# A change to a kernel

A Trainium2 kernel in raw Bass. Each change is traced through the code before it is run; then its result is given, and at the end why.

## The inputs

From the reference program:

~~~python
kernel_name = 'mk_early_fusion_d1_tok_img1024_r4_c20d71'
~~~

The reference program's inputs, by name, type and shape:

~~~text
x: float32 [64, 3, 112, 112]
txt: float32 [64, 32, 256]
L0_tok_W1: float32 [768, 256]
L0_tok_b1: float32 [256]
L0_tok_W2: float32 [256, 256]
L0_tok_b2: float32 [256]
L0_attn_w_attn: float32 [768, 256]
L0_attn_w_proj: float32 [256, 256]
L0_ffn_ln1_w: float32 [256]
L0_ffn_ln1_b: float32 [256]
L0_ffn_ln2_w: float32 [256]
L0_ffn_ln2_b: float32 [256]
L0_ffn_attn_gate_w: float32 [256, 8]
L0_ffn_q_w: float32 [8, 256, 128]
L0_ffn_q_b: float32 [8, 128]
L0_ffn_k_w: float32 [256, 128]
L0_ffn_k_b: float32 [128]
L0_ffn_v_w: float32 [256, 128]
L0_ffn_v_b: float32 [128]
L0_ffn_o_w: float32 [8, 128, 256]
L0_ffn_o_b: float32 [8, 256]
L0_ffn_rel_table: float32 [129, 128]
L0_ffn_ff_gate_w: float32 [256, 16]
L0_ffn_ff_w1: float32 [16, 256, 128]
L0_ffn_ff_b1: float32 [16, 128]
L0_ffn_ff_w2: float32 [16, 128, 256]
L0_ffn_ff_b2: float32 [16, 256]
~~~

## The kernel

This version passes the check below. Parts that the changes do not touch are left out, as marked.

~~~python
from contextlib import ExitStack
from itertools import islice
import concourse.bass as bass
from concourse import mybir
F32 = mybir.dt.float32
BF16 = mybir.dt.bfloat16
ALU = mybir.AluOpType
ACT = mybir.ActivationFunctionType
AX = mybir.AxisListType
NSEQ, NPATCH, NTEXT = 64, 49, 32
T = NPATCH + NTEXT
D = 256
DC = D // 128
PATCH = 3 * 16 * 16
PC = PATCH // 128
NB = 4
G = NSEQ // NB
GT = NB * T
GP = NB * NPATCH
NT = 3
TT = GT // NT
# ... lines 22 to 26 left out
RW = 2 * T - 1
KW = T + RW
# ... lines 29 to 35 stand in the diff
        self.sem, self.per = handle, per
    def at(self, g, n):
        return g * self.per + n
def build(nc, A, out):
    ctx = ExitStack()
    with ctx:
        def sb(name, shape, dt=F32):
            return ctx.enter_context(nc.sbuf_tensor(name, shape, dt))
        def bank(name):
            return ctx.enter_context(nc.psum_tensor(name, [128, 512], F32))
        def signal(name, per=1):
            return Signal(ctx.enter_context(nc.semaphore(name)), per)
        tok_w1 = sb("tok_w1", [128, PC, D])
        tok_w2 = sb("tok_w2", [128, DC, D])
# ... lines 50 to 52 left out
        wqkv = sb("wqkv", [128, DC, 3 * D])
        wproj = sb("wproj", [128, DC, D])
        ln1 = sb("ln1", [128, 2, DC])
        ln2 = sb("ln2", [128, 2, DC])
# ... lines 57 to 63 left out
        moa_ow = sb("moa_ow", [128, EA, D])
        moa_ob = sb("moa_ob", [EA, D])
        rel = sb("rel", [128, NREL])
        ff_gw = sb("ff_gw", [128, DC, EF])
        ff_w1 = sb("ff_w1", [128, DC, EF, FH])
        ff_b1 = sb("ff_b1", [128, EF])
        ff_w2 = sb("ff_w2", [128, EF, D])
        ff_b2 = sb("ff_b2", [3 * EF, D])
        ident = sb("ident", [128, 128])
# ... lines 73 to 76 left out
        neg_half = sb("neg_half", [TT, NT])
        xT = sb("xT", [128, PC, GP])
        tanh_t = sb("tanh_t", [128, DC, GP])
        pre_t = sb("pre_t", [128, DC, GP])
        h1T = tanh_t
        hT = sb("hT", [128, DC, NB, T])
        h_res = sb("h_res", [TT, NT, D])
        pad = sb("pad", [TT, 1])
        stats = sb("stats", [TT, NT, 6])
        meanvar = sb("meanvar", [TT, NT, 2])
# ... lines 87 to 92 stand in the diff
        s1max = sb("s1max", [T, 2, NH])
        p1T = sb("p1T", [T, NH, T])
        y_rec = sb("y_rec", [T, NH])
        yT = sb("yT", [128, DC, GT])
        src = sb("src", [TT, NT, D])
        qeT = sb("qeT", [128, EA, GT])
# ... lines 99 to 102 left out
        lg = sb("lg", [TT, NT * EF])
        one1 = sb("one1", [TT, NT * EF])
        one2 = sb("one2", [TT, NT * EF])
        tmp = sb("tmp", [TT, NT * EF])
        lg2 = sb("lg2", [TT, NT * EF])
# ... lines 108 to 116 left out
        gates1T = sb("gates1T", [EA, GT])
# ... lines 118 to 125 left out
        moa_x = sb("moa_x", [TT, NT, D])
# ... lines 127 to 129 left out
        gparts = sb("gparts", [TT, NT, 3, EF])
        y1 = ctxT[0:T].rearrange("p e t -> p (e t)")[:, 0:NB * D].rearrange("p (b d) -> p b d", b=NB)
        sel32 = sr[0:3 * EF].rearrange("p b e t -> p (b e t)")[:, 0:EF * FH]
        base = sb("base", [TT, NT, D])
        xn2T = sb("xn2T", [128, DC, GT])
        g2T = sb("g2T", [3 * EF, GT])
        g2Tb = sb("g2Tb", [3 * EF, GT], BF16)
# ... lines 137 to 140 left out
        pa = [bank(f"pa{i}") for i in range(4)]
        p_up = bank("p_up")
        p_gate = bank("p_gate")
        p_acc = [bank(f"p_acc{i}") for i in range(2)]
# ... lines 145 to 158 left out
        qk_ps = signal("qk_ps", 4)
# ... lines 160 to 177 left out
        g2T_ps = signal("g2T_ps")
# ... lines 179 to 183 left out
        nT_act = signal("nT_act", 2)
# ... lines 185 to 199 left out
        g2T_act = signal("g2T_act")
        relu_act = signal("relu_act", EF)
        acc_act = signal("acc_act", DC)
        a_step = signal("a_step", 0)
# ... lines 204 to 210 stand in the diff
        res_dve = signal("res_dve", 2)
        v2_dve = signal("v2_dve")
        lg_dve = signal("lg_dve", 2)
# ... lines 214 to 219 left out
        moa_dve = signal("moa_dve", 2)
        gparts_dve = signal("gparts_dve")
        hid_dve = signal("hid_dve", EF)
        out_dve = signal("out_dve", 2)
# ... lines 224 to 228 left out
        EARLY = [(tok_w1, "tok_w1"), (tok_w2, "tok_w2"), (tok_b1, "tok_b1"), (tok_b2, "tok_b2"), (ident, "ident"),
                 (wqkv, "wqkv"), (parity, "parity"), (alibi, "alibi"), (wproj, "wproj")]
        LATE = [(ln1, "ln1"), (ln2, "ln2"), (moa_gw, "moa_gw"), (moa_qw, "moa_qw"), (moa_qb, "moa_qb"),
                (moa_kw, "moa_kw"), (moa_kb, "moa_kb"), (moa_vw, "moa_vw"), (moa_ow, "moa_ow"),
                (moa_ob, "moa_ob"), (rel, "rel"), (rank, "rank"), (ff_gw, "ff_gw"), (ff_w1, "ff_w1"),
# ... lines 234 to 242 left out
        def _(sp):
# ... lines 244 to 249 left out
            sp.dma_start(hT[:, 0, :, NPATCH:T], A["txt"][0, :, 0]).then_inc(txt_in.sem, 16)
            sp.dma_start(hT[:, 1, :, NPATCH:T], A["txt"][0, :, 1]).then_inc(txt_in.sem, 16)
# ... lines 252 to 256 left out
            def body(g, do_b, do_next):
                if do_next:
# ... lines 259 to 261 left out
                    for c in range(DC):
                        sp.dma_start(hT[:, c, :, NPATCH:T], A["txt"][g + 1, :, c]).then_inc(txt_in.sem, 16)
# ... lines 264 to 272 left out
            sp.wait_ge(out_free.sem, 16 * (G + 1))
            sp.wait_ge(rel_out.sem, 16 * NB * G)
# ... lines 275 to 284 stand in the diff
                pe.wait_ge(x_in.sem, x_in.at(g, 16))
                for m in range(DC):
                    for c in range(PC):
                        last = mm(pa[m][:, 0:GP], tok_w1[:, c, m * 128:(m + 1) * 128], xT[:, c, :],
                                  start=(c == 0), stop=(c == PC - 1))
                    last.then_inc(u_ps.sem, 1)
            def embeddings(g):
# ... lines 292 to 298 stand in the diff
                pe.wait_ge(txt_in.sem, txt_in.at(g, 16 * DC))
                pe.wait_ge(hT_act.sem, hT_act.at(g, DC))
                flat = hT[:, :, :, :].rearrange("p c b t -> p c (b t)")
                for t in range(NT):
                    for m in range(DC):
                        last = nc.tensor.transpose(pa[t // 2][0:TT, (t % 2) * D + m * 128:(t % 2) * D + (m + 1) * 128],
                                                   flat[:, m, t * TT:(t + 1) * TT], ident[:, :])
# ... lines 306 to 321 stand in the diff
                        last = mm(pa[b][0:T, 0:D], nT[:, c, b * T:(b + 1) * T], wqkv[:, c, 2 * D:3 * D],
                                  start=(c == 0), stop=(c == DC - 1))
                    last.then_inc(v_ps.sem, 1)
            def body(g, do_b, do_next):
                left = iter(UNITS if do_b else [])
                gb = g - 1
                def fill(n):
                    nonlocal left, gb
                    for kind, e in islice(left, n):
                        if kind == "up":
                            if e == 0:
                                pe.wait_ge(xn2T_act.sem, xn2T_act.at(gb, 2))
                                pe.wait_ge(g2T_act.sem, g2T_act.at(gb, 1))
                            if e:
                                pe.wait_ge(hid_dve.sem, hid_dve.at(gb, e))
                            mm(p_gate[:, 0:GT], sel[:, e, :], g2Tb[:, :], start=True, stop=True)
                            if e:
                                pe.wait_ge(relu_act.sem, relu_act.at(gb, e))
                            for c in range(DC):
                                last = mm(p_up[:, 0:GT], ff_w1[:, c, e, :], xn2T[:, c, :],
                                          start=(c == 0), stop=(c == DC - 1))
                            last.then_inc(up_ps.sem, 1)
                        else:
                            pe.wait_ge(hid_dve.sem, hid_dve.at(gb, e + 1))
                            for m in range(DC):
                                mm(p_acc[m][:, 0:GT], ff_w2[:, e, m * 128:(m + 1) * 128], hid[:, e % 2, :],
                                   start=(e == 0), stop=False)
                            if e == EF - 1:
# ... lines 350 to 355 stand in the diff
                    pe.wait_ge(acc_act.sem, acc_act.at(gb, DC))
                    for t in range(NT):
                        dst = (p_up, p_up, p_gate)[t][0:TT, (t % 2) * D:(t % 2 + 1) * D]
                        for m in range(DC):
                            last = nc.tensor.transpose(dst[:, m * 128:(m + 1) * 128],
                                                       moeT[:, m, t * TT:(t + 1) * TT], ident[:, :])
                        if t:
                            last.then_inc(out_ps.sem, 1)
                def s1_scores(b):
# ... lines 365 to 370 left out
                    for i in range(HR):
                        for r in range(4):
                            c, par = i // 2, i % 2
                            rows = slice(32 * r, 32 * r + 32)
                            last = mm(pa[r][0:T, i * T:(i + 1) * T], qT[rows, c, par, b * T:(b + 1) * T],
                                      kT[rows, c, b * T:(b + 1) * T], start=True, stop=True,
                                      tile_position=(32 * r, 0))
                    last.then_inc(s1_ps.sem, 1)
                def p1_transposes(b):
# ... lines 380 to 384 left out
                    for j in range(NH):
                        last = nc.tensor.transpose(pa[j // 6][0:T, (j % 6) * T:(j % 6 + 1) * T],
                                                   s1[:, b % 2, j, :], ident[0:T, 0:T])
                        if j in (5, 11, NH - 1):
                            last.then_inc(p1T_ps.sem, 1)
                def y1_product(b):
                    for j in range(NH):
# ... lines 392 to 397 left out
                        last = mm(pa[3][0:T, head * (HD1 + 1):(head + 1) * (HD1 + 1)], p1T[:, j, :],
                                  v_aug[:, b, head, :], start=True, stop=True)
# ... lines 400 to 419 stand in the diff
                        last = nc.tensor.transpose(pa[m][:, b * T:(b + 1) * T], y1[:, b, m * 128:(m + 1) * 128],
                                                   ident[0:T, 0:T])
                    last.then_inc(yT_ps.sem, 1)
                fill(1)
                pe.wait_ge(yT_act.sem, yT_act.at(g, DC))
                for t in range(NT):
                    for c in range(DC):
                        last = mm(pa[2 + t // 2][0:TT, (t % 2) * D:(t % 2 + 1) * D], yT[:, c, t * TT:(t + 1) * TT],
# ... lines 428 to 436 stand in the diff
                if not do_b:
                    pe.wait_ge(w_late.sem, W_LATE)
                    pe.wait_ge(const_done.sem, 2)
                for b in range(NB):
                    for c in range(DC):
                        last = mm(pa[0][0:T, b * EA:(b + 1) * EA], nT[:, c, b * T:(b + 1) * T], moa_gw[:, c, :],
                                  start=(c == 0), stop=(c == DC - 1))
                last.then_inc(lg1_ps.sem, 1)
                for c in range(DC):
                    last = mm(pa[1][:, 0:GT], moa_kw[:, c, :], nT[:, c, :], start=(c == 0), stop=(c == DC - 1))
                last.then_inc(k2_ps.sem, 1)
                for b in range(NB):
                    for c in range(DC):
                        last = mm(pa[2][0:T, b * HD:(b + 1) * HD], nT[:, c, b * T:(b + 1) * T], moa_vw[:, c, :],
                                  start=(c == 0), stop=(c == DC - 1))
                last.then_inc(v2_ps.sem, 1)
                for e in range(EA):
                    i = (e + 3) % 4
                    if e == 1:
                        pe.wait_ge(lg_dve.sem, lg_dve.at(g, 1))
# ... lines 457 to 479 left out
                def p2_transposes(b):
                    pe.wait_ge(p2_pool.sem, p2_pool.at(g, b + 1))
                    for i in range(2):
                        if b == 0:
                            pe.wait_ge(sr_act.sem, sr_act.at(g, 2 * (NB - 1) + i + 1))
                        for j in range(4):
                            last = nc.tensor.transpose(pa[i][0:T, j * T:(j + 1) * T], sr[:, b, 4 * i + j, 0:T],
                                                       ident[0:T, 0:T])
                        last.then_inc(p2T_ps.sem, 1)
                def ctx_product(b):
                    for i in range(2):
# ... lines 491 to 497 left out
                        mm(pa[2 + i][:, 0:4 * T], v2[:, b, :],
# ... lines 499 to 502 left out
                fill(3)
                for b in range(NB):
                    fill(1)
                    p2_transposes(b)
                    fill(1)
# ... lines 508 to 510 left out
                for b in range(NB):
                    last = mm(pa[1][0:EA, b * T:(b + 1) * T], gates1[:, b, :], ident[0:T, 0:T], start=True, stop=True)
                last.then_inc(g1T_ps.sem, 1)
# ... lines 514 to 555 stand in the diff
            patches(0)
# ... lines 557 to 563 stand in the diff
            A_ = nc.scalar.activation
            def hidden(g):
                for m in range(DC):
                    act.wait_ge(u_ps.sem, u_ps.at(g, m + 1))
                    A_(tanh_t[:, m, :], pa[m][:, 0:GP], ACT.Tanh, bias=tok_b1h[:, m:m + 1], scale=0.5)
                    A_(pre_t[:, m, :], pa[m][:, 0:GP], ACT.Identity, bias=tok_b1[:, m:m + 1]).then_inc(u_act.sem, 1)
# ... lines 570 to 584 stand in the diff
                    else:
                        last = A_(kT[:, i - 2, :], pa[i][:, 0:GT], ACT.Copy)
                    last.then_inc(qk_act.sem, 1)
            def values(g):
                for n, b in enumerate((2, 3, 0, 1)):
                    act.wait_ge(v_ps.sem, v_ps.at(g, n + 1))
                    A_(v_aug[:, b, :, 0:HD1], pa[b][0:T, 0:D].rearrange("p (h d) -> p h d", h=NH),
                       ACT.Copy).then_inc(v_act.sem, 1)
            def body(g, do_b, do_next):
                left = iter(UNITS if do_b else [])
                gb = g - 1
                def fill(n):
                    nonlocal left, gb
                    for kind, e in islice(left, n):
                        if kind == "up":
                            act.wait_ge(up_ps.sem, up_ps.at(gb, e + 1))
                            A_(relu_t[:, e % 2, :], p_up[:, 0:GT], ACT.Relu, bias=ff_b1[:, e:e + 1]).then_inc(relu_act.sem, 1)
                def b_end():
                    if do_b:
                        for m in range(DC):
                            act.wait_ge(acc_ps.sem, acc_ps.at(gb, m + 1))
                            A_(moeT[:, m, :], p_acc[m][:, 0:GT], ACT.Copy).then_inc(acc_act.sem, 1)
                def store():
                    if do_b:
                        act.wait_ge(out_dve.sem, out_dve.at(gb, 2))
                        act.dma_start(out[gb], out_t[:, :, :]).then_inc(out_free.sem, 16)
                def s1_soft(b):
                    act.wait_ge(s1_sub.sem, s1_sub.at(g, b + 1))
                    A_(s1[:, b % 2], s1[:, b % 2], ACT.Exp).then_inc(s1_exp.sem, 1)
                def p1_out(b):
                    for i in range(3):
                        act.wait_ge(p1T_ps.sem, p1T_ps.at(g, 3 * b + i + 1))
                        n = (6, 6, NH - 12)[i]
                        A_(p1T[:, 6 * i:6 * i + n, :], pa[i][0:T, 0:n * T].rearrange("p (h t) -> p h t", h=n),
# ... lines 619 to 641 stand in the diff
                        act.wait_ge(w_late.sem, W_LATE)
                    A_(nT[:, m, :], pa[m][:, 0:GT], ACT.Identity, scale=ln1[:, 0, m:m + 1],
                       bias=ln1[:, 1, m:m + 1]).then_inc(xnT_act.sem, 1)
                fill(1)
                act.wait_ge(k2_ps.sem, k2_ps.at(g, 1))
                A_(krel[:, :, 0:T], pa[1][:, 0:GT].rearrange("p (b t) -> p b t", b=NB), ACT.Identity,
                   bias=moa_kb[:, 0:1]).then_inc(k2_act.sem, 1)
                for e in range(EA):
                    act.wait_ge(qe_ps.sem, qe_ps.at(g, e + 1))
                    A_(qeT[:, e, :], pa[(e + 3) % 4][:, 0:GT], ACT.Identity, scale=HD ** -0.5,
                       bias=moa_qb[:, e:e + 1]).then_inc(qe_act.sem, 1)
                def s2_out(b):
                    for i in range(2):
                        act.wait_ge(sr_ps.sem, sr_ps.at(g, 4 * b + i + 1))
                        A_(sr[:, b, 2 * i:2 * i + 2, :],
                           pa[i][0:T, 0:2 * KW].rearrange("p (e k) -> p e k", e=2), ACT.Copy).then_inc(sr_act.sem, 1)
                def s2_soft(b):
                    act.wait_ge(s2_sub.sem, s2_sub.at(g, b + 1))
                    A_(sr[:, b, :, 0:T], sr[:, b, :, 0:T], ACT.Exp).then_inc(s2_exp.sem, 1)
                def p2_out(b):
                    for i in range(2):
                        act.wait_ge(p2T_ps.sem, p2T_ps.at(g, 2 * b + i + 1))
                        A_(p2T[:, 4 * i:4 * i + 4, :], pa[i][0:T, 0:4 * T].rearrange("p (e t) -> p e t", e=4),
                           ACT.Copy).then_inc(p2T_act.sem, 1)
                def ctx_out(b):
                    act.wait_ge(ctx_ps.sem, ctx_ps.at(g, 2 * b + 1))
                    A_(ctxT[:, 0:4, b * T:(b + 1) * T], pa[2][:, 0:4 * T].rearrange("p (e t) -> p e t", e=4),
                       ACT.Copy).then_inc(ctx_act.sem, 1)
                s2_out(0)
                act.wait_ge(gdiff_dve.sem, gdiff_dve.at(g, 1))
                A_(gexp[0:T, 0:NB], gdiff[0:T, 0:NB], ACT.Exp).then_inc(gexp_act.sem, 1)
# ... lines 673 to 675 left out
                fill(3)
                for b in range(NB):
                    fill(1)
# ... lines 679 to 681 left out
                    fill(1)
                    ctx_out(b)
                act.wait_ge(g1T_ps.sem, g1T_ps.at(g, 1))
# ... lines 685 to 703 stand in the diff
                    values(g + 1)
                else:
                    gb = g
                    left = iter(UNITS)
                    gates2_out()
                    fill(2 * EF)
                    b_end()
                    store()
            act.wait_ge(w_early.sem, W_EARLY)
            act.wait_ge(const_done.sem, 1)
# ... lines 714 to 720 stand in the diff
        def _(pool):
            nc.gpsimd.memset(neg_half[:, :], -0.5).then_inc(pool_const.sem, 1)
            nc.gpsimd.memset(v_aug[:, :, :, HD1:HD1 + 1], 1.0).then_inc(pool_const.sem, 1)
            def power(g, n):
                pool.wait_ge(var_dve.sem, var_dve.at(g, n))
                nc.gpsimd.tensor_tensor(rstd[:, :], vareps[:, :], neg_half[:, :], ALU.pow).then_inc(rstd_pool.sem, 1)
            def body(g, do_b, do_next):
# ... lines 728 to 732 left out
                power(g, 2)
                power(g, 3)
                def s2_sum(b):
                    pool.wait_ge(relb_in[b].sem, relb_in[b].at(g, 16))
                    nc.gpsimd.tensor_tensor(sr[:, b, :, 0:T], sr[:, b, :, 0:T], relb[:, b],
                                            ALU.add).then_inc(s2_add.sem, 1)
# ... lines 739 to 750 left out
                for b in range(1, NB):
                    s2_sum(b)
# ... lines 753 to 761 stand in the diff
        @block.vector
        def _(dve):
# ... lines 764 to 766 left out
            steps = [0]
            def step(g, ins):
# ... lines 769 to 775 stand in the diff
                V.memset(pad[:, :], 0.0)
                for t in range(NT):
# ... lines 778 to 783 stand in the diff
                                           ALU.subtract, ALU.mult)
                if done is None:
                    step(g, last)
                else:
                    last.then_inc(done.sem, 1)
            def hidden(g):
                for m in range(DC):
                    dve.wait_ge(u_act.sem, u_act.at(g, m + 1))
                    V.scalar_tensor_tensor(h1T[:, m, :], tanh_t[:, m, :], 1.0, pre_t[:, m, :], ALU.add,
# ... lines 793 to 801 stand in the diff
                gb = g - 1
                def fill(n):
                    nonlocal left, gb
                    for kind, e in islice(left, n):
                        if kind == "up":
                            dve.wait_ge(relu_act.sem, relu_act.at(gb, e + 1))
                            V.tensor_tensor(hid[:, e % 2, :], relu_t[:, e % 2, :], p_gate[:, 0:GT],
                                            ALU.mult).then_inc(hid_dve.sem, 1)
                def b_end():
                    if do_b:
                        dve.wait_ge(out_ps.sem, out_ps.at(gb, 1))
                        dve.wait_ge(out_free.sem, out_free.at(gb, 16))
                        V.tensor_tensor(out_t[:, 0:2, :], base[:, 0:2, :], p_up[0:TT, :].rearrange("p (t d) -> p t d", t=2),
                                        ALU.add).then_inc(out_dve.sem, 1)
                        dve.wait_ge(out_ps.sem, out_ps.at(gb, 2))
                        V.tensor_tensor(out_t[:, 2, :], base[:, 2, :], p_gate[0:TT, 0:D], ALU.add).then_inc(out_dve.sem, 1)
                def two_best(P, n, E, k):
# ... lines 819 to 823 left out
                    for logits, top, one in ((lg, top1, one1), (lg2, top2, one2)):
                        step(g, V.tensor_reduce(top[0:P, 0:n], v(logits), AX.X, ALU.max))
                        step(g, V.tensor_tensor(v(tmp), v(logits), wide(top), ALU.is_equal))
                        step(g, V.tensor_tensor(v(tmp), v(tmp), ranks, ALU.mult))
# ... lines 828 to 834 left out
                def gate_values(P, n, E, k, target, done):
# ... lines 836 to 840 left out
                    step(g, V.tensor_scalar(gone[0:P, 0:n], gexp[0:P, 0:n], 1.0, None, ALU.add))
                    step(g, V.reciprocal(g1[0:P, 0:n], gone[0:P, 0:n]))
                    V.tensor_tensor(g2[0:P, 0:n], g1[0:P, 0:n], gexp[0:P, 0:n], ALU.mult)
                    step(g, V.tensor_tensor(v(one1), v(one1), wide(g1), ALU.mult))
                    step(g, V.tensor_tensor(v(one2), v(one2), wide(g2), ALU.mult))
                    last = V.tensor_tensor(target, v(one1), v(one2), ALU.add)
                    if done is None:
                        step(g, last)
                    else:
                        last.then_inc(done.sem, 1)
                def s1_bias(b):
                    dve.wait_ge(s1_ps.sem, s1_ps.at(g, b + 1))
                    if b >= 2 or do_b:
                        dve.wait_ge(p1T_ps.sem, p1T_ps.at(g, 3 * (b - 1)))
                    for r in range(4):
                        last = V.tensor_tensor(s1[:, b % 2, HR * r:HR * r + HR, :],
                                               pa[r][0:T, 0:HR * T].rearrange("p (h t) -> p h t", h=HR),
                                               alibi[:, HR * r * T:HR * (r + 1) * T].rearrange("p (h t) -> p h t", h=HR),
                                               ALU.add)
# ... lines 860 to 862 left out
                def y1_out(b):
                    dve.wait_ge(y1_ps.sem, y1_ps.at(g, b + 1))
                    y = pa[3][0:T, 0:NH * (HD1 + 1)].rearrange("p (h d) -> p h d", h=NH)
                    step(g, V.reciprocal(y_rec[:, :], y[:, :, HD1]))
# ... lines 867 to 879 stand in the diff
                    V.tensor_scalar(moa_qb[:, :], moa_qb[:, :], HD ** -0.5, None, ALU.mult)
                    for b in range(NB):
                        V.tensor_copy(krel[:, b, T + T - 1 - MAXP:T + T + MAXP], rel[:, :])
                        V.tensor_copy(krel[:, b, T:T + T - 1 - MAXP], rel[:, 0:1].broadcast_to((128, T - 1 - MAXP)))
# ... lines 884 to 893 stand in the diff
                    dve.wait_ge(out_free.sem, out_free.at(gb, 16))
# ... lines 895 to 901 stand in the diff
                dve.wait_ge(v2_ps.sem, v2_ps.at(g, 1))
                V.tensor_tensor(v2[:, :, :], pa[2][0:T, :].rearrange("p (b d) -> p b d", b=NB),
                                moa_vb[:, :].unsqueeze(1).broadcast_to((T, NB, HD)), ALU.add).then_inc(v2_dve.sem, 1)
                dve.wait_ge(lg_dve.sem, lg_dve.at(g, 1))
# ... lines 906 to 914 left out
                def s2_factor(b):
                    dve.wait_ge(s2_exp.sem, s2_exp.at(g, b + 1))
                    step(g, V.tensor_reduce(s2sum[:, b, :], sr[:, b, :, 0:T], AX.X, ALU.add))
                    step(g, V.reciprocal(s2rec[:, b, :], s2sum[:, b, :]))
# ... lines 919 to 932 left out
                fill(3)
                for b in range(NB):
                    fill(1)
                    if b + 1 < NB:
                        s2_factor(b + 1)
                    if b + 2 < NB:
# ... lines 939 to 965 stand in the diff
                step(g, V.tensor_copy(ghi[:, :, :], gates2[:, :, :]))
                V.tensor_copy(gparts[:, :, 0, :], ghi[:, :, :])
                step(g, V.tensor_tensor(gates2[:, :, :], gates2[:, :, :], ghi[:, :, :], ALU.subtract))
                step(g, V.tensor_copy(gmid[:, :, :], gates2[:, :, :]))
                V.tensor_copy(gparts[:, :, 1, :], gmid[:, :, :])
                V.tensor_tensor(gparts[:, :, 2, :], gates2[:, :, :], gmid[:, :, :],
                                ALU.subtract).then_inc(gparts_dve.sem, 1)
                if do_next:
                    assert steps[0] == FIRST_STEPS + BODY_STEPS, steps[0]
                else:
                    gb = g
                    left = iter(UNITS)
                    fill(2 * EF)
                    b_end()
# ... lines 980 to 986 stand in the diff
           L0_ffn_ln1_b, L0_ffn_ln2_w, L0_ffn_ln2_b, L0_ffn_attn_gate_w, L0_ffn_q_w, L0_ffn_q_b, L0_ffn_k_w,
           L0_ffn_k_b, L0_ffn_v_w, L0_ffn_v_b, L0_ffn_o_w, L0_ffn_o_b, L0_ffn_rel_table, L0_ffn_ff_gate_w,
# ... lines 989 to 992 left out
    def rows(a, *shape):
# ... lines 994 to 996 left out
    patches = np.asarray(x).reshape(NSEQ, 3, 7, 16, 7, 16).transpose(0, 2, 4, 1, 3, 5).reshape(G, GP, PC, 128)
    text = np.asarray(txt).reshape(G, NB, NTEXT, DC, 128)
    arrays = {
        "x": patches.transpose(0, 3, 2, 1),
        "txt": text.transpose(0, 4, 3, 1, 2),
        "tok_w1": rows(L0_tok_W1), "tok_w2": rows(L0_tok_W2),
        "tok_b1": rows(L0_tok_b1), "tok_b2": rows(L0_tok_b2),
        "wqkv": rows(np.asarray(L0_attn_w_attn).T), "wproj": rows(np.asarray(L0_attn_w_proj).T),
        "ln1": np.stack([rows(L0_ffn_ln1_w), rows(L0_ffn_ln1_b)], 1),
        "ln2": np.stack([rows(L0_ffn_ln2_w), rows(L0_ffn_ln2_b)], 1),
        "moa_gw": rows(L0_ffn_attn_gate_w),
        "moa_qw": np.asarray(L0_ffn_q_w).reshape(EA, DC, 128, HD).transpose(2, 1, 0, 3),
        "moa_qb": np.asarray(L0_ffn_q_b).T,
        "moa_kw": rows(L0_ffn_k_w), "moa_kb": np.asarray(L0_ffn_k_b).reshape(HD, 1),
        "moa_vw": rows(L0_ffn_v_w), "moa_vb": np.asarray(L0_ffn_v_b).reshape(1, HD),
# ... lines 1012 to 1040 left out
~~~

## The check

Each version is built for the chip and then run in the instruction-level simulator with its race detector on. The run must end, and the outputs must be finite and agree with the reference within bounds. A version can fail by a data race, a semaphore race, a deadlock, NaN or inf, wrong values, a read of memory that it has not written, or a refusal by the build. The simulator fills memory that was never written with NaN and refuses most reads of bytes that still belong to an earlier tile.

## Change 1, to the kernel above

~~~diff
--- before.py
+++ after.py
@@ -29,7 +29,7 @@
 EF, FH = 16, 128
 EPS = 1e-5
 BIG = 1e30
-FIRST_STEPS, BODY_STEPS = 2, 56
+FIRST_STEPS, BODY_STEPS = 2, 55
 UNITS = [("up", 0)] + [u for e in range(1, EF) for u in (("up", e), ("down", e - 1))] + [("down", EF - 1)]
 class Signal:
     def __init__(self, handle, per):
@@ -87,6 +87,8 @@
         vareps = sb("vareps", [TT, NT])
         rstd = sb("rstd", [TT, NT])
         normed = sb("normed", [TT, NT, D])
+        h_new = sb("h_new", [TT, NT, D])
+        normed1 = sb("normed1", [TT, NT, D])
         nT = sb("nT", [128, DC, GT])
         v_aug = sb("v_aug", [T, NB, NH, HD1 + 1])
         s1 = sb("s1", [T, 2, NH, T])
@@ -204,7 +206,8 @@
         h1_dve = signal("h1_dve", DC)
         hres_dve = signal("hres_dve", 2)
         var_dve = signal("var_dve", 4)
-        norm_dve = signal("norm_dve", 3)
+        norm1_dve = signal("norm1_dve")
+        norm_dve = signal("norm_dve", 2)
         s1_max = signal("s1_max", NB)
         s1_add = signal("s1_add", NB)
         y1_dve = signal("y1_dve", NB)
@@ -275,10 +278,10 @@
         @block.tensor
         def _(pe):
             mm = nc.tensor.matmul
-            def transpose_tiles(source, rows):
+            def transpose_tiles(source, banks):
                 for m in range(DC):
                     for t in range(NT):
-                        last = nc.tensor.transpose(pa[rows + m][:, t * TT:(t + 1) * TT],
+                        last = nc.tensor.transpose(banks[m][:, t * TT:(t + 1) * TT],
                                                    source[:, t, m * 128:(m + 1) * 128], ident[0:TT, 0:TT])
                     yield last
             def patches(g):
@@ -292,7 +295,7 @@
                 pe.wait_ge(h1_dve.sem, h1_dve.at(g, DC))
                 for m in range(DC):
                     for c in range(DC):
-                        last = mm(pa[2 + m][:, 0:GP], tok_w2[:, c, m * 128:(m + 1) * 128], h1T[:, c, :],
+                        last = mm(pa[m][:, 0:GP], tok_w2[:, c, m * 128:(m + 1) * 128], h1T[:, c, :],
                                   start=(c == 0), stop=(c == DC - 1))
                     last.then_inc(emb_ps.sem, 1)
             def token_major(g):
@@ -306,16 +309,16 @@
                     if t:
                         last.then_inc(htok_ps.sem, 1)
             def normed_tokens(g):
-                pe.wait_ge(norm_dve.sem, norm_dve.at(g, 1))
-                for last in transpose_tiles(normed, 0):
+                pe.wait_ge(norm1_dve.sem, norm1_dve.at(g, 1))
+                for last in transpose_tiles(normed1, pa[0:2]):
                     last.then_inc(nT_ps.sem, 1)
-            def queries_keys_values(g):
-                pe.wait_ge(nT_act.sem, nT_act.at(g, 2))
-                for i in (2, 3, 0, 1):
+            def queries_keys(g, chunks):
+                for i in chunks:
                     for c in range(DC):
                         last = mm(pa[i][:, 0:GT], wqkv[:, c, i * 128:(i + 1) * 128], nT[:, c, :],
                                   start=(c == 0), stop=(c == DC - 1))
                     last.then_inc(qk_ps.sem, 1)
+            def values(g):
                 for n, b in enumerate((2, 3, 0, 1)):
                     pe.wait_ge(qk_act.sem, qk_act.at(g, n + 1))
                     for c in range(DC):
@@ -350,6 +353,12 @@
                                 for m in range(DC):
                                     mm(p_acc[m][:, 0:GT], ff_b2[:, m * 128:(m + 1) * 128], g2T[:, :],
                                        start=False, stop=True).then_inc(acc_ps.sem, 1)
+                def gates_transposed(gb):
+                    pe.wait_ge(gparts_dve.sem, gparts_dve.at(gb, 1))
+                    for t in range(NT):
+                        last = mm(p_acc[1][0:3 * EF, t * TT:(t + 1) * TT], gparts[:, t].rearrange("p k e -> p (k e)"),
+                                  ident[0:TT, 0:TT], start=True, stop=True)
+                    last.then_inc(g2T_ps.sem, 1)
                 def b_end():
                     if not do_b:
                         return
@@ -400,20 +409,17 @@
                     last.then_inc(y1_ps.sem, 1)
                 s1_scores(0)
                 if do_b:
-                    pe.wait_ge(gparts_dve.sem, gparts_dve.at(gb, 1))
-                    for t in range(NT):
-                        last = mm(p_up[0:3 * EF, t * TT:(t + 1) * TT], gparts[:, t].rearrange("p k e -> p (k e)"),
-                                  ident[0:TT, 0:TT], start=True, stop=True)
-                    last.then_inc(g2T_ps.sem, 1)
+                    gates_transposed(gb)
+                fill(1)
                 s1_scores(1)
-                for b in range(NB):
-                    fill(1)
+                fill(1)
+                for b in range(NB):
                     p1_transposes(b)
                     fill(1)
                     y1_product(b)
                     if b + 2 < NB:
                         s1_scores(b + 2)
-                fill(1)
+                    fill(1)
                 pe.wait_ge(y1_dve.sem, y1_dve.at(g, NB))
                 for m in range(DC):
                     for b in range(NB):
@@ -428,9 +434,9 @@
                                   wproj[:, c, :], start=(c == 0), stop=(c == DC - 1))
                     if t:
                         last.then_inc(proj_ps.sem, 1)
-                fill(8)
-                pe.wait_ge(norm_dve.sem, norm_dve.at(g, 2))
-                for last in transpose_tiles(normed, 0):
+                fill(7)
+                pe.wait_ge(norm_dve.sem, norm_dve.at(g, 1))
+                for last in transpose_tiles(normed, pa[0:2]):
                     last.then_inc(xnT_ps.sem, 1)
                 fill(1)
                 pe.wait_ge(xnT_act.sem, xnT_act.at(g, 2))
@@ -514,42 +520,48 @@
                 pe.wait_ge(ctx_act.sem, ctx_act.at(g, NB))
                 pe.wait_ge(ctx_dve.sem, ctx_dve.at(g, NB))
                 pe.wait_ge(g1T_act.sem, g1T_act.at(g, 1))
-                for t in range(NT):
+                if do_next:
+                    patches(g + 1)
+                def moa_output(t):
                     dst = pa[2 + t // 2][0:TT, (t % 2) * D:(t % 2 + 1) * D]
                     for e in range(EA):
                         mm(dst, ctxT[:, e, t * TT:(t + 1) * TT], moa_ow[:, e, :], start=(e == 0), stop=False)
                     last = mm(dst, gates1T[:, t * TT:(t + 1) * TT], moa_ob[:, :], start=False, stop=True)
                     if t:
                         last.then_inc(moa_ps.sem, 1)
-                if do_next:
-                    patches(g + 1)
+                moa_output(0)
+                if do_next:
+                    embeddings(g + 1)
+                moa_output(1)
+                if do_next:
+                    token_major(g + 1)
+                moa_output(2)
                 fill(2 * EF)
-                if do_next:
-                    embeddings(g + 1)
                 b_end()
                 if do_next:
-                    token_major(g + 1)
-                pe.wait_ge(norm_dve.sem, norm_dve.at(g, 3))
-                for last in transpose_tiles(normed, 2):
+                    normed_tokens(g + 1)
+                    pe.wait_ge(moa_dve.sem, moa_dve.at(g, 2))
+                    pe.wait_ge(nT_act.sem, nT_act.at(g + 1, 2))
+                    queries_keys(g + 1, (2, 3))
+                pe.wait_ge(norm_dve.sem, norm_dve.at(g, 2))
+                if do_b:
+                    pe.wait_ge(out_dve.sem, out_dve.at(gb, 2))
+                for last in transpose_tiles(normed, (p_up, p_gate)):
                     last.then_inc(xn2T_ps.sem, 1)
+                if do_next:
+                    queries_keys(g + 1, (0, 1))
                 pe.wait_ge(xn2T_act.sem, xn2T_act.at(g, 2))
                 for t in range(NT):
                     for c in range(DC):
-                        last = mm(pa[2][0:TT, t * EF:(t + 1) * EF], xn2T[:, c, t * TT:(t + 1) * TT], ff_gw[:, c, :],
+                        last = mm(p_acc[0][0:TT, t * EF:(t + 1) * EF], xn2T[:, c, t * TT:(t + 1) * TT], ff_gw[:, c, :],
                                   start=(c == 0), stop=(c == DC - 1))
                 last.then_inc(lg2_ps.sem, 1)
                 if do_next:
-                    normed_tokens(g + 1)
-                    pe.wait_ge(lg_dve.sem, lg_dve.at(g, 2))
-                    queries_keys_values(g + 1)
+                    values(g + 1)
                 else:
                     gb = g
                     left = iter(UNITS)
-                    pe.wait_ge(gparts_dve.sem, gparts_dve.at(gb, 1))
-                    for t in range(NT):
-                        last = mm(p_up[0:3 * EF, t * TT:(t + 1) * TT], gparts[:, t].rearrange("p k e -> p (k e)"),
-                                  ident[0:TT, 0:TT], start=True, stop=True)
-                    last.then_inc(g2T_ps.sem, 1)
+                    gates_transposed(gb)
                     fill(2 * EF)
                     b_end()
             pe.wait_ge(w_early.sem, W_EARLY)
@@ -557,7 +569,9 @@
             embeddings(0)
             token_major(0)
             normed_tokens(0)
-            queries_keys_values(0)
+            pe.wait_ge(nT_act.sem, nT_act.at(0, 2))
+            queries_keys(0, (2, 3, 0, 1))
+            values(0)
             loop(pe, body)
         @block.scalar
         def _(act):
@@ -570,15 +584,15 @@
             def embedded(g):
                 for m in range(DC):
                     act.wait_ge(emb_ps.sem, emb_ps.at(g, m + 1))
-                    A_(hT[:, m, :, 0:NPATCH], pa[2 + m][:, 0:GP].rearrange("p (b t) -> p b t", b=NB), ACT.Identity,
+                    A_(hT[:, m, :, 0:NPATCH], pa[m][:, 0:GP].rearrange("p (b t) -> p b t", b=NB), ACT.Identity,
                        bias=tok_b2[:, m:m + 1], scale=0.5).then_inc(hT_act.sem, 1)
             def normed_tokens(g):
                 for m in range(DC):
                     act.wait_ge(nT_ps.sem, nT_ps.at(g, m + 1))
                     A_(nT[:, m, :], pa[m][:, 0:GT], ACT.Copy).then_inc(nT_act.sem, 1)
-            def queries_keys(g):
-                for n, i in enumerate((2, 3, 0, 1)):
-                    act.wait_ge(qk_ps.sem, qk_ps.at(g, n + 1))
+            def queries_keys(g, first, chunks):
+                for n, i in enumerate(chunks):
+                    act.wait_ge(qk_ps.sem, qk_ps.at(g, first + n))
                     if i < 2:
                         for par in range(2):
                             last = A_(qT[:, i, par, :], pa[i][:, 0:GT], ACT.Copy, scale=parity[:, par:par + 1])
@@ -619,23 +633,24 @@
                            ACT.Copy).then_inc(p1T_act.sem, 1)
                 def gates2_out():
                     act.wait_ge(g2T_ps.sem, g2T_ps.at(gb, 1))
-                    A_(g2T[:, :], p_up[0:3 * EF, 0:GT], ACT.Copy)
-                    A_(g2Tb[:, :], p_up[0:3 * EF, 0:GT], ACT.Copy).then_inc(g2T_act.sem, 1)
+                    A_(g2T[:, :], p_acc[1][0:3 * EF, 0:GT], ACT.Copy)
+                    A_(g2Tb[:, :], p_acc[1][0:3 * EF, 0:GT], ACT.Copy).then_inc(g2T_act.sem, 1)
                 if do_b:
                     gates2_out()
                 s1_soft(0)
-                for b in range(NB):
-                    fill(1)
+                fill(1)
+                fill(1)
+                for b in range(NB):
                     p1_out(b)
+                    fill(1)
                     if b + 1 < NB:
                         s1_soft(b + 1)
                     fill(1)
-                fill(1)
                 for m in range(DC):
                     act.wait_ge(yT_ps.sem, yT_ps.at(g, m + 1))
                     A_(yT[:, m, :], pa[m][:, 0:GT], ACT.Copy).then_inc(yT_act.sem, 1)
                 fill(1)
-                fill(8)
+                fill(7)
                 for m in range(DC):
                     act.wait_ge(xnT_ps.sem, xnT_ps.at(g, m + 1))
                     if not do_b:
@@ -685,19 +700,19 @@
                 A_(gates1T[:, :], pa[1][0:EA, 0:GT], ACT.Copy).then_inc(g1T_act.sem, 1)
                 if do_next:
                     hidden(g + 1)
+                    embedded(g + 1)
                 fill(2 * EF)
                 b_end()
                 if do_next:
-                    embedded(g + 1)
+                    normed_tokens(g + 1)
+                    queries_keys(g + 1, 1, (2, 3))
                 for m in range(DC):
                     act.wait_ge(xn2T_ps.sem, xn2T_ps.at(g, m + 1))
-                    A_(xn2T[:, m, :], pa[2 + m][:, 0:GT], ACT.Identity, scale=ln2[:, 0, m:m + 1],
+                    A_(xn2T[:, m, :], (p_up, p_gate)[m][:, 0:GT], ACT.Identity, scale=ln2[:, 0, m:m + 1],
                        bias=ln2[:, 1, m:m + 1]).then_inc(xn2T_act.sem, 1)
-                if do_next:
-                    normed_tokens(g + 1)
                 store()
                 if do_next:
-                    queries_keys(g + 1)
+                    queries_keys(g + 1, 3, (0, 1))
                 act.wait_ge(gdiff_dve.sem, gdiff_dve.at(g, 2))
                 A_(gexp[:, 0:NT], gdiff[:, 0:NT], ACT.Exp).then_inc(gexp_act.sem, 1)
                 if do_next:
@@ -714,7 +729,7 @@
             hidden(0)
             embedded(0)
             normed_tokens(0)
-            queries_keys(0)
+            queries_keys(0, 1, (2, 3, 0, 1))
             values(0)
             loop(act, body)
         @block.gpsimd
@@ -753,9 +768,9 @@
                     p2_scale(b - 1)
                     s2_less_max(b)
                 p2_scale(NB - 1)
-                power(g, 4)
-                if do_next:
-                    power(g + 1, 1)
+                if do_next:
+                    power(g, 4)
+                power(g, 5)
             pool.wait_ge(pool_const.sem, 2)
             power(0, 1)
             loop(pool, body)
@@ -769,7 +784,7 @@
                 steps[0] += 1
                 ins.then_inc(a_step.sem, 1)
                 dve.wait_ge(a_step.sem, g * BODY_STEPS + steps[0])
-            def normalise(g, source, target, n, done):
+            def normalise(g, source, target, n, done, meanwhile=None):
                 for t in range(NT):
                     last = V.bn_stats(stats[:, t, :], source[:, t, :])
                 step(g, last)
@@ -778,6 +793,8 @@
                     last = V.bn_aggr(meanvar[:, t, :], stats[:, t, :])
                 step(g, last)
                 V.tensor_scalar(vareps[:, :], meanvar[:, :, 1], EPS, None, ALU.add).then_inc(var_dve.sem, 1)
+                if meanwhile:
+                    meanwhile()
                 dve.wait_ge(rstd_pool.sem, rstd_pool.at(g, n))
                 for t in range(NT):
                     last = V.tensor_scalar(target[:, t, :], source[:, t, :], meanvar[:, t, 0:1], rstd[:, t:t + 1],
@@ -793,9 +810,9 @@
                                            ALU.mult).then_inc(h1_dve.sem, 1)
             def tokens(g):
                 dve.wait_ge(htok_ps.sem, htok_ps.at(g, 1))
-                V.tensor_copy(h_res[:, 0:2, :], pa[0][0:TT, :].rearrange("p (t d) -> p t d", t=2)).then_inc(hres_dve.sem, 1)
+                V.tensor_copy(h_new[:, 0:2, :], pa[0][0:TT, :].rearrange("p (t d) -> p t d", t=2)).then_inc(hres_dve.sem, 1)
                 dve.wait_ge(htok_ps.sem, htok_ps.at(g, 2))
-                V.tensor_copy(h_res[:, 2, :], pa[1][0:TT, 0:D]).then_inc(hres_dve.sem, 1)
+                V.tensor_copy(h_new[:, 2, :], pa[1][0:TT, 0:D]).then_inc(hres_dve.sem, 1)
             def body(g, do_b, do_next):
                 steps[0] = FIRST_STEPS
                 left = iter(UNITS if do_b else [])
@@ -867,13 +884,15 @@
                     V.tensor_tensor(y1[:, b, :].rearrange("p (h d) -> p h d", h=NH), y[:, :, 0:HD1],
                                     y_rec[:, :].unsqueeze(2).broadcast_to((T, NH, HD1)), ALU.mult).then_inc(y1_dve.sem, 1)
                 s1_bias(0)
+                fill(1)
                 s1_bias(1)
-                for b in range(NB):
-                    fill(2)
+                fill(1)
+                for b in range(NB):
+                    fill(1)
                     y1_out(b)
                     if b + 2 < NB:
                         s1_bias(b + 2)
-                fill(1)
+                    fill(1)
                 fill(1)
                 if not do_b:
                     dve.wait_ge(w_late.sem, W_LATE)
@@ -884,10 +903,10 @@
                         V.tensor_copy(krel[:, b, T + T + MAXP:KW], rel[:, NREL - 1:NREL].broadcast_to((128, T - 1 - MAXP)))
                     V.tensor_copy(sel[:, :, :].rearrange("p e f -> p (e f)"), sel32[:, :]).then_inc(const_done.sem, 1)
                 dve.wait_ge(proj_ps.sem, proj_ps.at(g, 1))
-                V.tensor_tensor(h_res[:, 0:2, :], h_res[:, 0:2, :], pa[2][0:TT, :].rearrange("p (t d) -> p t d", t=2),
+                V.tensor_tensor(h_res[:, 0:2, :], h_new[:, 0:2, :], pa[2][0:TT, :].rearrange("p (t d) -> p t d", t=2),
                                 ALU.add).then_inc(res_dve.sem, 1)
                 dve.wait_ge(proj_ps.sem, proj_ps.at(g, 2))
-                V.tensor_tensor(h_res[:, 2, :], h_res[:, 2, :], pa[3][0:TT, 0:D], ALU.add).then_inc(res_dve.sem, 1)
+                V.tensor_tensor(h_res[:, 2, :], h_new[:, 2, :], pa[3][0:TT, 0:D], ALU.add).then_inc(res_dve.sem, 1)
                 dve.wait_ge(res_dve.sem, res_dve.at(g, 2))
                 fill(1)
                 if do_b:
@@ -895,7 +914,7 @@
                 normalise(g, h_res, src, 2, None)
                 fill(3)
                 normalise(g, src, normed, 3, norm_dve)
-                fill(4)
+                fill(3)
                 fill(1)
                 dve.wait_ge(lg1_ps.sem, lg1_ps.at(g, 1))
                 V.tensor_copy(lg[0:T, 0:NB * EA], pa[0][0:T, 0:NB * EA]).then_inc(lg_dve.sem, 1)
@@ -939,27 +958,25 @@
                         s2_top(b + 2)
                     fill(1)
                     ctx_out(b)
+                if do_next:
+                    hidden(g + 1)
                 dve.wait_ge(moa_ps.sem, moa_ps.at(g, 1))
                 V.tensor_tensor(moa_x[:, 0:2, :], src[:, 0:2, :], pa[2][0:TT, :].rearrange("p (t d) -> p t d", t=2),
                                 ALU.add).then_inc(moa_dve.sem, 1)
+                if do_next:
+                    tokens(g + 1)
+                    dve.wait_ge(hres_dve.sem, hres_dve.at(g + 1, 2))
+                    normalise(g, h_new, normed1, 4, norm1_dve)
                 dve.wait_ge(moa_ps.sem, moa_ps.at(g, 2))
                 V.tensor_tensor(moa_x[:, 2, :], src[:, 2, :], pa[3][0:TT, 0:D], ALU.add).then_inc(moa_dve.sem, 1)
-                if do_next:
-                    hidden(g + 1)
                 dve.wait_ge(moa_dve.sem, moa_dve.at(g, 2))
                 fill(2 * EF)
-                normalise(g, moa_x, normed, 4, norm_dve)
-                b_end()
+                normalise(g, moa_x, normed, 5, norm_dve, meanwhile=b_end)
                 if do_b:
                     dve.wait_ge(out_dve.sem, out_dve.at(gb, 2))
-                step(g, V.tensor_tensor(base[:, :, :], h_res[:, :, :], moa_x[:, :, :], ALU.add))
-                if do_next:
-                    tokens(g + 1)
+                V.tensor_tensor(base[:, :, :], h_res[:, :, :], moa_x[:, :, :], ALU.add)
                 dve.wait_ge(lg2_ps.sem, lg2_ps.at(g, 1))
-                V.tensor_copy(lg[:, 0:NT * EF], pa[2][0:TT, 0:NT * EF]).then_inc(lg_dve.sem, 1)
-                if do_next:
-                    dve.wait_ge(hres_dve.sem, hres_dve.at(g + 1, 2))
-                    normalise(g, h_res, normed, 5, norm_dve)
+                V.tensor_copy(lg[:, 0:NT * EF], p_acc[0][0:TT, 0:NT * EF]).then_inc(lg_dve.sem, 1)
                 dve.wait_ge(lg_dve.sem, lg_dve.at(g, 2))
                 two_best(TT, NT, EF, 2)
                 gate_values(TT, NT, EF, 2, gates2[:, :, :], None)
@@ -980,7 +997,7 @@
             hidden(0)
             tokens(0)
             dve.wait_ge(hres_dve.sem, hres_dve.at(0, 2))
-            normalise(0, h_res, normed, 1, norm_dve)
+            normalise(0, h_new, normed1, 1, norm1_dve)
             assert steps[0] == FIRST_STEPS
             loop(dve, body)
 def kernel(x, txt, L0_tok_W1, L0_tok_b1, L0_tok_W2, L0_tok_b2, L0_attn_w_attn, L0_attn_w_proj, L0_ffn_ln1_w,
~~~

### Trace

1. The diff, in order.
- Constants: `BODY_STEPS` goes 56 to 55.
- SBUF: new `h_new` and `normed1`, each [81, 3, 256] F32.
- Semaphores: `norm_dve` per 3 becomes `norm1_dve` (per 1) plus `norm_dve` (per 2). `var_dve` stays at per 4.
- PE helpers: `transpose_tiles` takes banks; embeddings move from `pa[2 + m]` to `pa[m]`; `queries_keys` and `values` are split.
- PE gates: `gates_transposed` writes `p_acc[1]` instead of `p_up`.
- PE fills: redistributed around the first attention; `fill(8)` becomes 7.
- PE tail: `moa_output` interleaves with the next group; xn2 transposes go to `p_up`/`p_gate`, and router logits to `p_acc[0]`.
- ACT: matching banks, fills and order.
- Pool: `power(g, 4)` only under `do_next`, then `power(g, 5)` always.
- DVE: `meanwhile` hook, `h_new`, `normed1`, normalise numbers 4 and 5, and no step on `base`.

2. Does the step count still close? The removed `step(g, V.tensor_tensor(base...))` is one step. The old pair of late normalises and the new pair each contribute two steps apiece. 56 - 1 = 55, so the assert in a `do_next` body holds. FIRST_STEPS stays 2.

3. Who writes the new buffers first? `tokens(0)` writes all three slices of `h_new`, `hres_dve` is waited, and `normalise(0, h_new, normed1, 1, norm1_dve)` reads it. `h_res` is written from `h_new` plus projection before its first read in normalise 2. `tokens(g + 1)` overwrites `h_new` after that add, on the same engine, with many waits between. The growth is 2 * 3072 = 6144 bytes per partition; the total cannot be formed from the printed lines.

4. Can the gate transpose in `p_acc[1]` collide? PE reached it after the preceding `b_end` waited `acc_act.at(gb, DC)`, so ACT had read both accumulators. The first "down" unit writes `p_acc[1]` after "up 0", which waits `g2T_act`, raised after both ACT reads. Logits in `p_acc[0]` are copied by DVE before the next group's `hid_dve`, which "down 0" waits for. Both banks are ordered.

5. Fill alignment for a middle group. UNITS has 1 + 30 + 1 = 32 entries.
- PE: up0, `s1_scores(1)`, up1, then at b=0 down0 and up2.
- ACT: `s1_soft(0)`, up0, up1, `p1_out(0)`, down0 (nothing), `s1_soft(1)`, up2.
- DVE: `s1_bias(0)`, up0, `s1_bias(1)`, up1, down0 (nothing), `y1_out(0)`, `s1_bias(2)`, up2.

Up1 on PE needs `hid_dve` 1 and `relu_act` 1, both reachable from up0. Up2 needs `hid_dve` 2, given before `y1_out(0)`. `s1_bias(2)` needs `p1T_ps` 3, raised by `p1_transposes(0)`. The remaining units drain in `fill(2 * EF)`. No cycle appears in the printed lines; the bank waits at the head of `s1_scores` are left out.

6. Interleaved tail, middle group. `patches(g + 1)` fills `pa[0]` and `pa[1]`. ACT reads them and raises `u_act`; DVE then raises `h1_dve`. `embeddings` waits `h1_dve` DC before rewriting those banks. `token_major` waits `hT_act` DC, after ACT's reads. `normed_tokens` waits `norm1_dve.at(g + 1, 1)` = g + 2: one initial increment plus g + 1 bodies, and DVE has copied `pa[0]` and `pa[1]` by then. `moa_output(1)` finishes `pa[2]` before `moa_ps` is raised, so DVE does not read it early. Key chunks in `pa[2]` and `pa[3]` wait `moa_dve` 2; query chunks in `pa[0]` and `pa[1]` have the `nT_act` wait ahead of them.

7. Do the xn2 transposes race with the output sums in `p_up`/`p_gate`? PE waits `out_dve.at(gb, 2)`, raised after DVE's read of `p_gate`. DVE reaches those sums inside `meanwhile` after `var_dve`, needing only `out_ps`, which PE gives in its `b_end` beforehand. ACT's `store()` waits the same count. The next "up 0" waits `xn2T_act` 2. Closed, for a middle group.

8. Is dropping the step on `base` a same-engine hazard? The Trainium skill's VectorE page says a read-after-write with no semaphore between is unsafe. The next reader of `base` is a later `b_end`; before it come the `lg_dve` copy, its wait and the whole chain of steps, so later instructions of an in-order engine have finished. `h_res` and `moa_x` are rewritten only in later phases. Closed.

9. Count `var_dve`, at(g, n) = 4g + n. Every `normalise` call raises it once.
- Before the loop: normalise 1 gives 1, and Pool's `power(0, 1)` waits for 1.
- Body 0: normalise 2, 3, 4, 5 give 2, 3, 4, 5. Pool waits for 2, 3, 4, 5.
- Body 7 starts at 29. It gives 30, 31, 32, 33, and Pool waits for 28 + 2 to 28 + 5, the same numbers.
- Body 14 ends at 61.

The steady state closes, because `power(g, 5)` stands where `power(g + 1, 1)` stood.

10. What happens in the last body, g = 15, with `do_next` false? DVE runs normalise 2 (62) and normalise 3 (63). The call numbered 4 is inside `if do_next:` and is skipped. `normalise(g, moa_x, normed, 5, norm_dve, meanwhile=b_end)` then raises `var_dve` to 64. Pool does `power(15, 2)` at 62 and `power(15, 3)` at 63, skips `power(g, 4)`, and enters `power(g, 5)`. That executes `pool.wait_ge(var_dve.sem, var_dve.at(g, n))` with 4 * 15 + 5 = 65.

11. Can another increment supply the 65th? The printed raise is in `normalise`. The only calls are one before the loop and those counted above. The counts of the earlier version agree: its last body ended with `power(g, 4)` waiting 64. A further `normalise` could only come after DVE passes the current one. DVE first runs `b_end`, which can finish, then stands at `dve.wait_ge(rstd_pool.sem, rstd_pool.at(g, n))` with n = 5. The per of `rstd_pool` is left out, but `power` raises it once per call. With per 4, consistent with the earlier numbering, DVE needs 65 and only 63 have been raised. Pool waits on DVE and DVE on Pool.

12. Who else stops? PE in body 15 waits `norm_dve.at(15, 2)` = 32. Thirty came from bodies 0 to 14 and one from normalise 3, so 31 stand and the 32nd follows the stuck wait. ACT then waits on `xn2T_ps`. `out[15]` is never stored. The loop driver is left out, but `do_next` must be false once, since `g + 1` would index past the inputs and the `else` branch carries the last feed-forward.

13. Weighing. Banks, fills and buffer reuse close in the first and middle groups wherever the lines are printed, so no earlier failure is shown. The skipped count in the last group does not depend on the schedule: `var_dve` stops at 64 against a wait for 65. The forecast is a hang of Pool and VectorE in the final body, with TensorE and ScalarE behind them.

Verdict before the run: it deadlocks (chance of passing: 3 in 100).

### Result

The version deadlocked.

~~~text
DeadlockException: Deadlock detected!
simulate(): machine quiescent with 20 timeline(s) still parked — deadlock:
  core 0 I-202: parked on SemWait { wait: SyncWait { sync_type: semaphore, id: 111, ant_name: Some("out_free"), wait_mode: sem_ge_imm, wait_value: Some(272), wait_reg: None }, receive_overhead_ns: 0 }
  core 0 I-2107: parked on SemWait { wait: SyncWait { sync_type: semaphore, id: 165, ant_name: Some("norm_dve"), wait_mode: sem_ge_imm, wait_value: Some(32), wait_reg: None }, receive_overhead_ns: 12 }
  core 0 I-2936: parked on SemWait { wait: SyncWait { sync_type: semaphore, id: 133, ant_name: Some("xn2T_ps"), wait_mode: sem_ge_imm, wait_value: Some(31), wait_reg: None }, receive_overhead_ns: 8 }
  core 0 I-3131: parked on SemWait { wait: SyncWait { sync_type: semaphore, id: 163, ant_name: Some("var_dve"), wait_mode: sem_ge_imm, wait_value: Some(65), wait_reg: None }, receive_overhead_ns: 35 }
  core 0 I-4202: parked on SemWait { wait: SyncWait { sync_type: semaphore, id: 182, ant_name: Some("rstd_pool"), wait_mode: sem_ge_imm, wait_value: Some(65), wait_reg: None }, receive_overhead_ns: 7 }
[cut]
~~~

## Trying a fix

Step 10 found it: Pool's `var_dve` wait for 65 is `power(15, 5)` against 64 raises, and VectorE's `rstd_pool` wait for 65 is step 11's. Both sides must use number 4 when `do_next` is false, since nothing takes that number there.

~~~diff
--- before.py
+++ after.py
@@ -771,5 +771,5 @@
                 if do_next:
                     power(g, 4)
-                power(g, 5)
+                power(g, 5 if do_next else 4)
             pool.wait_ge(pool_const.sem, 2)
             power(0, 1)
@@ -972,5 +972,5 @@
                 dve.wait_ge(moa_dve.sem, moa_dve.at(g, 2))
                 fill(2 * EF)
-                normalise(g, moa_x, normed, 5, norm_dve, meanwhile=b_end)
+                normalise(g, moa_x, normed, 5 if do_next else 4, norm_dve, meanwhile=b_end)
                 if do_b:
                     dve.wait_ge(out_dve.sem, out_dve.at(gb, 2))
~~~

In body 15 Pool now waits for 64, which `normalise` raises, and its own 64th `rstd_pool` increment, likely per 4, releases VectorE. `norm_dve` then reaches 32, so TensorE and ScalarE follow. Bodies 0 to 14 keep their numbers, and no space or step count changes. The risk is a fault in the last feed-forward tail, which never ran; its printed waits on banks, gates and `out_dve` close, so passing is likely. Chance of passing: 90 in 100.

The patched version passed the check.

The patch cures the fault. The run, in the simulator and not on a chip, ends with outputs within bounds, so the last body completes. It gives up no overlap and no part of the change, and adds no waits. The try calls a per of 4 for `rstd_pool` likely, because its line is left out; the message settles it, since `rstd_pool.at(15, 5)` is 65 only with a per of 4. "Both sides must" holds for renumbering; neither hunk was run alone.

## Why change 1 failed

The rule comes from the code: `at` returns `g * self.per + n`, and each wait is for at least that number, so once a call is skipped, the numbers after it ask for one increment more than the calls have raised. Before the change the call under `do_next` carried the last number, so skipping it left no gap. A chip would hang too (not run): the Trainium skill's page on debugging hangs names unsatisfiable semaphore waits as a cause.

The trace in hindsight. The forecast was right, and steps 9 to 11 decided it. Step 1 gives the shape of the new buffers as [81, 3, 256]; `TT` is `GT // NT` = 324 / 3 = 108, so it is [108, 3, 256], and step 3's bytes per partition stand. Step 4's "the preceding `b_end` waited `acc_act.at(gb, DC)`" holds from body 2; in body 1 the preceding `b_end` returned at once, but no printed line had yet used `p_acc[1]`, and in the printed lines body 0 had put only its router logits in `p_acc[0]`. Step 7's "needing only `out_ps`" leaves out the wait on `out_free` in `b_end`, a count that VectorE has already waited for earlier in the same body. Step 11 inferred the per of `rstd_pool` and step 12 the final false `do_next` from left-out lines; the deadlock message and the pass agree with both. Step 5 left the bank waits of `s1_scores` open; the patched version shows no fault there in the simulator.

To carry over. When a change renumbers the calls that raise or wait for a signal and one of them is conditional, recount the increments and every matching wait in each group that skips it: a skipped call that raises the signal leaves a gap unless no later wait's number still counts it.
